# A change to a kernel

A Trainium2 kernel in raw Bass. Each change is traced through the code before it is run; then its result is given, and at the end why.

## The inputs

From the reference program:

~~~python
kernel_name = 'mk_adaln_attn_ffn_d2_seqx_r4_5018b5'
~~~

The reference program's inputs, by name, type and shape:

~~~text
x: float32 [8, 256, 256]
cond_1024: float32 [8, 256]
L0_cond_Wx: float32 [256, 1024]
L0_cond_Wh: float32 [256, 1024]
L0_cond_b: float32 [1024]
L0_attn_Wq: float32 [256, 256]
L0_attn_Wk: float32 [256, 256]
L0_attn_Wv: float32 [256, 256]
L0_attn_Wo: float32 [256, 256]
L0_cond2_Wx: float32 [256, 256]
L0_cond2_Wh: float32 [256, 256]
L0_cond2_b: float32 [256]
L0_ffn_Wm: float32 [256, 256]
L0_ffn_bm: float32 [256]
L0_ffn_expert_emb: float32 [32, 16]
L0_ffn_W1: float32 [16, 32, 128]
L0_ffn_b1: float32 [16, 128]
L0_ffn_W2: float32 [16, 128, 32]
L0_ffn_b2: float32 [16, 32]
L0_ffn_Wo: float32 [256, 256]
L0_ffn_bo: float32 [256]
L1_cond_Wx: float32 [256, 1024]
L1_cond_Wh: float32 [256, 1024]
L1_cond_b: float32 [1024]
L1_attn_Wq: float32 [256, 256]
L1_attn_bq: float32 [256]
L1_attn_Wk: float32 [256, 256]
L1_attn_bk: float32 [256]
L1_attn_Wv: float32 [256, 2048]
L1_attn_bv: float32 [2048]
L1_attn_gamma: float32 [256]
L1_attn_beta: float32 [256]
L1_cond2_W_z: float32 [256, 256]
L1_cond2_U_z: float32 [256, 256]
L1_cond2_C_z: float32 [256, 256]
L1_cond2_b_z: float32 [256]
L1_cond2_W_r: float32 [256, 256]
L1_cond2_U_r: float32 [256, 256]
L1_cond2_C_r: float32 [256, 256]
L1_cond2_b_r: float32 [256]
L1_cond2_W: float32 [256, 256]
L1_cond2_U: float32 [256, 256]
L1_cond2_C: float32 [256, 256]
L1_cond2_b: float32 [256]
L1_ffn_Wg: float32 [8, 256]
L1_ffn_routing_bias: float32 [8]
L1_ffn_W1: float32 [8, 682, 256]
L1_ffn_W2: float32 [8, 682, 256]
L1_ffn_W3: float32 [8, 256, 682]
L1_ffn_Ws1: float32 [682, 256]
L1_ffn_Ws2: float32 [682, 256]
L1_ffn_Ws3: float32 [256, 682]
~~~

## The kernel

This version passes the check below. Parts that the changes do not touch are left out, as marked.

~~~python
import math
from contextlib import ExitStack
from dataclasses import dataclass
import numpy as np
import concourse.bass as bass
from concourse import mybir
F32 = mybir.dt.float32
F16 = mybir.dt.float16
U32 = mybir.dt.uint32
ALU = mybir.AluOpType
ACT = mybir.ActivationFunctionType
AX_X = mybir.AxisListType.X
P = 128
B = 8
# ... lines 15 to 17 left out
C = 16
# ... lines 19 to 32 left out
EA = E2 + 1
# ... lines 34 to 47 left out
    return (routes if slot in (6, 8, 9, 10, 11, 14, 15) else attends if slot in (0, 2, 3, 4, 5, 7) else
            emits if slot == 1 else lambda i: False)
# ... lines 50 to 63 left out
def pipeline_one(nc, t, xs, hs1, x2d, late, qkv):
    with ExitStack() as ctx:
        def sb(name, shape, dt=F32):
            return ctx.enter_context(nc.sbuf_tensor(name, shape, dt))
        def sem(name):
            return ctx.enter_context(nc.semaphore(name))
# ... lines 70 to 210 left out
        loaded_const, rest_in, e_in, rest_hi, rest_lo, rest_row, row2_sent = (
            sem("s_" + n) for n in ("const", "rest", "e", "hi", "lo", "row", "row2"))
# ... lines 213 to 244 left out
        with ExitStack() as st:
            def stage(name, shape):
                return st.enter_context(nc.sbuf_tensor("st_" + name, shape, F32))
# ... lines 248 to 255 left out
            cleared = st.enter_context(nc.semaphore("cleared"))
# ... lines 257 to 273 left out
            block = st.enter_context(nc.Block())
            @block.sync
            def _(sp):
                for dst, src in loads[0::2]:
                    sp.dma_start(dst, src).then_inc(loaded, 16)
                sp.wait_ge(row_done, 8)
                sp.dma_start(brow[1:2, 0:G4], s_bl[0:1, 0:G4]).then_inc(row_sent, 16)
                for dst, src in first_rest[0::2]:
                    sp.dma_start(dst, src).then_inc(rest_in, 16)
                sp.wait_ge(row_sent, 16)
            @block.scalar
            def _(act):
                for dst, src in loads[1::2]:
                    act.dma_start(dst, src).then_inc(loaded, 16)
                act.dma_start(xs[:, :, LAG * CW:(LAG + 2) * CW],
                              t["x"].rearrange("(k p) n -> p k n", p=P)[:, :, 0:2 * CW]).then_inc(loaded_x, 16)
                act.wait_ge(loaded, 16 * len(loads))
                for src, hi, _lo, f in jobs():
                    act.activation(hi, src, ACT.Copy, scale=f).then_inc(hi_done, 1)
                act.wait_ge(cleared, 1)
                for a, b, f in bias_jobs():
                    act.activation(brow[0:1, a:b], s_b[0:1, a:b], ACT.Copy, scale=f).then_inc(hi_done, 1)
                for dst, src in first_rest[1::2]:
                    act.dma_start(dst, src).then_inc(rest_in, 16)
            @block.vector
            def _(dve):
                dve.memset(brow[:, :], 0.0).then_inc(cleared, 1)
                dve.memset(lh[:, :, :, :, :, :], 0.0).then_inc(cleared, 1)
                dve.memset(cl[:, :], 0.0).then_inc(cleared, 1)
                dve.memset(ones2[:, :], 1.0).then_inc(cleared, 1)
                dve.memset(x1_h[:, :, :], 0.0).then_inc(cleared, 1)
                dve.memset(v_pad[:, :, :, :], 0.0).then_inc(cleared, 1)
                for n, (src, hi, lo, f) in enumerate(jobs()):
                    dve.wait_ge(hi_done, n + 1)
                    dve.scalar_tensor_tensor(out=lo, in0=src, scalar=f, in1=hi, op0=ALU.mult,
                                             op1=ALU.subtract).then_inc(lo_done, 1)
                for n, (a, b, f) in enumerate(bias_jobs()):
                    dve.wait_ge(hi_done, NJ + n + 1)
                    dve.scalar_tensor_tensor(out=s_bl[0:1, a:b], in0=s_b[0:1, a:b], scalar=f, in1=brow[0:1, a:b],
                                             op0=ALU.mult, op1=ALU.subtract).then_inc(row_done, 1)
                dve.wait_ge(lo_done, NJ)
                dve.wait_ge(cleared, 6)
                for j in range(2):
                    dve.tensor_copy(lh[:, j, 0, :, 0, 0:B], h0e[:, j]).then_inc(lo_done, 1)
                for j, hist in enumerate((c_hh, c_hl)):
                    dve.tensor_copy(hist[:, :, CW - B:CW], h0c[:, j]).then_inc(lo_done, 1)
            @block.gpsimd
            def _(pool):
                pool.memset(xs[:, :, 0:LAG * CW], 0.0).then_inc(xs_cleared, 1)
                pool.memset(xs[:, :, (LAG + NCH) * CW:], 0.0).then_inc(xs_cleared, 1)
                pool.wait_ge(loaded_x, 16)
                pool.wait_ge(xs_cleared, 2)
        l_pe, l_turn, l_act, l_part, l_cell, l_tanh = (
            sem("l_" + n) for n in ("pe", "turn", "act", "part", "cell", "tanh"))
        l_hi, l_32, l_lo = (sem("l_" + n) for n in ("hi", "32", "lo"))
        c_pe, c_hi, c_32, c_lo = (sem("c_" + n) for n in ("pe", "hi", "32", "lo"))
        x_split, ac_copied, e_reset = (sem(n) for n in ("x_split", "ac_copied", "e_reset"))
        z_full, z_free, xy_full = sem("z_full"), sem("z_free"), sem("xy_full")
        y_full, y_free, gp_full, gp_free, v_full, v_read = (
            sem(n) for n in ("y_full", "y_free", "gp_full", "gp_free", "v_full", "v_read"))
        g_32, acc_done, e_kept = sem("g_32"), sem("acc_done"), sem("e_kept")
        nd_full, nd_read, d_max, d_inv, att_done, at_hi, at_split = (
            sem(n) for n in ("nd_full", "nd_read", "d_max", "d_inv", "att1_done", "at_hi", "at_split"))
        x1_done, x1_split, x1_kept = (sem(n) for n in ("x1_done", "x1_split", "x1_kept"))
        tk_hi, route, route_t, wt_hi = (sem(n) for n in ("tk_hi", "route", "route_t", "wt_hi"))
        om_hi, om_split, x2_done, x2_split, x2_sent = (
            sem(n) for n in ("om_hi", "om_split", "x2_done", "x2_split", "x2_sent"))
        vt_in, vt_one, vt_pe, vt_read = (sem("vt_" + n) for n in ("in", "one", "pe", "read"))
        pre_a, pre_q, pre_g, v_sum, prep_hi, prep_lo, prep_set, row_in, rows_out = (
            sem("p_" + n) for n in ("a", "q", "g", "v_sum", "hi", "lo", "set", "row_in", "rows_out"))
        n_mean, n_d, n_sq, n_var, n_va, n_sqrt, n_root, n_diag, n_spread, n_x, n_hi, n_lo = (
            sem("n_" + n) for n in ("mean", "d", "sq", "var", "va", "sqrt", "root", "diag", "spread", "x", "hi", "lo"))
        ROUTE = 2 * NH + 11
        rest_p = sem("rest_p")
# ... lines 348 to 398 left out
        with ExitStack() as st:
            pad_sent = st.enter_context(nc.semaphore("pad_sent1"))
            x_first = st.enter_context(nc.semaphore("x_first"))
            block = st.enter_context(nc.Block())
            @block.vector
            def _(dve):
                dve.tensor_copy(x_h[:, :, :], xs_at(0)).then_inc(x_first, 1)
                dve.wait_ge(x_first, 1)
                dve.tensor_tensor(x_l[:, :, :], xs_at(0), x_h[:, :, :], ALU.subtract).then_inc(x_first, 1)
            @block.tensor
            def _(pe):
                for par in range(2):
                    for j in range(4):
                        pe.matmul(lg_b[par][:, j, :, :], x1_h[:, 0, :], x1_h[:, 0, :], start=(j == 0), stop=True,
                                  skip_group_check=True)
                pe.wait_ge(x_first, 2)
                project_quad(pe, "a", 0, 0, 0, x_h, x_l, True)
            @block.sync
            def _(sp):
                sp.dma_start(x2d[:, :, NI * CW:(NI + 2) * CW], xs[:, :, 0:2 * CW]).then_inc(pad_sent, 16)
                sp.wait_ge(pad_sent, 16)
        block = ctx.enter_context(nc.Block())
        @block.sync
        def _(sp):
            k2, row = "(k p) n -> p k n", "(a n) -> a n"
            for dst, src in consts:
                sp.dma_start(dst, src).then_inc(loaded_const, 16)
            sp.dma_start(x_rest[0], x_rest[1]).then_inc(loaded_const, 16)
            for n in ("e_wx", "e_wh"):
                sp.dma_start(s_w[n], t[n].rearrange(k2, p=P)).then_inc(e_in, 16)
            for g, n in enumerate("zrh"):
                r = slice(g * D, (g + 1) * D)
                sp.dma_start(s_c[:, :, r], t["g_c" + n].rearrange(k2, p=P)).then_inc(vt_in, 16)
                sp.dma_start(s_gb[0:1, r], t["g_b" + n].rearrange(row, a=1)).then_inc(vt_in, 16)
            sp.dma_start(s_cz[:, :, :], t["cond"].rearrange(k2, p=P)).then_inc(vt_in, 16)
            sp.dma_start(late.own[:, :, :], t["k_own"]).then_inc(vt_in, 16)
            sp.dma_start(late.iota[:, :, :].rearrange("p e j -> p (e j)"), t["k_iota4"]).then_inc(vt_in, 16)
            sp.wait_ge(rest_row, len(rest_bias))
            sp.dma_start(brow[1:2, G4:BR], s_bl[0:1, G4:BR]).then_inc(row2_sent, 16)
            for i in range(LAG, NI):
                sp.wait_ge(x2_done, i - LAG + 1)
                sp.dma_start(x2d[:, :, i * CW:(i + 1) * CW], x2[:, :, :]).then_inc(x2_sent, 16)
                if i == NCH:
                    for dst, src in pre_loads:
                        sp.dma_start(dst, src).then_inc(pre_a, 16)
                    sp.wait_ge(nd_full, 2 * NCH)
                    sp.dma_start(s_q, t["l_wq"].rearrange(k2, p=P)).then_inc(pre_q, 16)
                    sp.dma_start(s_k, t["l_wk"].rearrange(k2, p=P)).then_inc(pre_q, 16)
                elif i == NCH + 1:
                    sp.wait_ge(v_sum, NSV + 1)
                    sp.dma_start(bv_dram.rearrange("(p k) -> p k", p=P), s_bv[:, :]).then_inc(row_in, 16)
                    for g, n in enumerate("zrh"):
                        r = slice(g * D, (g + 1) * D)
                        sp.dma_start(s_x[:, :, r], t["g_w" + n].rearrange(k2, p=P)).then_inc(pre_g, 16)
                        sp.dma_start(s_u[:, :, r], t["g_u" + n].rearrange(k2, p=P)).then_inc(pre_g, 16)
                    sp.wait_ge(row_in, 16)
                    sp.dma_start(s_ab[0:1, 2 * D:3 * D], bv_dram.rearrange("(a n) -> a n", a=1)).then_inc(row_in, 16)
                elif i == NCH + 2:
                    sp.wait_ge(prep_lo, NSP)
                    sp.dma_start(late.rrow[1:2, :], s_rl[0:1, :]).then_inc(rows_out, 16)
                    sp.dma_start(qkv.brow[1:2, :], s_abl[0:1, :]).then_inc(rows_out, 16)
            sp.wait_ge(rows_out, 32)
            sp.wait_ge(x2_sent, 16 * NCH)
        @block.tensor
        def _(pe):
# ... lines 464 to 704 left out
        @block.scalar
        def _(act):
# ... lines 707 to 733 left out
            def spread(i, slot):
# ... lines 735 to 744 left out
                act.activation(gs[:, n % 2], gp[:, 0:KT, :], ACT.Copy).then_inc(gp_free, 1)
            def misc(i, slot):
# ... lines 747 to 753 left out
                elif slot == 1 and attends(i):
                    act.wait_ge(v_full, i)
                    v4 = gp[:, KT:2 * KT, :].rearrange("p k n -> p (k n)").rearrange("p (j e d) -> p j e d", e=2, d=16)
                    for e in range(2):
                        last = act.activation(v_pad[:, :, e, 16 * e:16 * (e + 1)], v4[:, :, e, :], ACT.Copy, scale=1.0 / S)
                    last.then_inc(v_read, 1)
                elif slot in (4, 6) and attends(i):
# ... lines 761 to 764 left out
                    act.activation(nd[:, m], gp[:, KT:2 * KT, :], ACT.Copy).then_inc(nd_read, 1)
                if slot in (6, 9) and routes(i):
                    act.wait_ge(z_full, Z_AT[i, slot] + 1)
                    act.activation(tk_h[:, :, :], z[:, 0:KT * HALF].rearrange("p (k n) -> p k n", n=HALF), ACT.Copy,
                                   scale=1.0 / S).then_inc(tk_hi, 1)
                elif slot in (8, 10) and routes(i):
                    o = (slot - 8) // 2 * HALF
                    act.wait_ge(z_full, Z_AT[i, slot] + 1)
                    act.activation(tst[:, i % 2, :, o:o + HALF], z[:, :].rearrange("p (h n) -> p h n", n=HALF),
                                   ACT.Copy).then_inc(z_free, 1)
# ... lines 775 to 777 left out
                elif slot == 15 and routes(i):
                    act.wait_ge(z_full, Z_AT[i, slot] + 1)
                    act.activation(b2s[:, :, :], z[:, 0:D].rearrange("p (k n) -> p k n", n=CW), ACT.Copy,
                                   scale=1.0 / S).then_inc(z_free, 1)
                if slot == 10 and i < NCH - 1:
                    act.wait_ge(x_split, 3 * i + 1)
                    act.activation(x_h[:, :, :], xq[:, :, :], ACT.Copy).then_inc(x_split, 1)
            def rest_high(i, slot):
# ... lines 786 to 793 left out
                act.activation(hi, src, ACT.Copy, scale=f).then_inc(rest_hi, 1)
                if n < len(rest_bias):
                    a, b, f = rest_bias[n]
                    act.activation(brow[0:1, a:b], s_b[0:1, a:b], ACT.Copy, scale=f).then_inc(rest_hi, 1)
            def split_high(i, slot):
# ... lines 799 to 812 left out
                act.activation(hi, src, ACT.Copy, scale=f).then_inc(prep_hi, 1)
# ... lines 814 to 854 left out
            act.activation(late.ident_h[:, :], ident[:, :], ACT.Copy)
        @block.gpsimd
        def _(pool):
            def keep_e(i, part):
                a, b = ((0, (C - E0) * B), ((C - E0) * B, CW))[part]
                src = fl[:, 1, :, E0 * B:CW] if part == 0 else fl[:, 1, :, 0:E0 * B]
                pool.wait_ge(l_32, i * C + (0 if part == 0 else E0))
                pool.tensor_copy(hs1[:, :, i * CW + a:i * CW + b], src).then_inc(e_kept, 1)
            pool.memset(s_one[0:1, :], 1.0).then_inc(vt_one, 1)
            pool.memset(late.ones2[:, :], 1.0).then_inc(vt_one, 1)
            for i, slot in steps():
                if i > LAG and slot in (0, E0 - 1):
                    keep_e(i, 0 if slot == 0 else 1)
                if slot == 7 and attends(i):
                    pool.wait_ge(x1_done, i)
                    pool.tensor_copy(xs_at(i - 1), x1[:, :, :]).then_inc(x1_kept, 1)
                if slot == 12 and routes(i):
                    pool.wait_ge(route_t, i - 1)
                    pool.tensor_scalar(rt[:, 4, :, :], rt[:, 1, :, :], -1.0, 1.0, ALU.mult, ALU.add).then_inc(rest_p, 1)
                if slot == 10 and i < NCH - 1:
                    pool.wait_ge(l_pe, i * C + slot + 1)
                    pool.tensor_copy(xq[:, :, :], xs_at(i + 1)).then_inc(x_split, 1)
                    pool.wait_ge(x_split, 3 * i + 2)
                    pool.tensor_tensor(x_l[:, :, :], xq[:, :, :], x_h[:, :, :], ALU.subtract).then_inc(x_split, 1)
        @block.vector
        def _(dve):
# ... lines 881 to 886 left out
            def cell(i, slot):
                n = i * C + slot
                dve.wait_ge(l_act, n + 1)
                dve.scalar_tensor_tensor(out=pl_[:, 0, :], in0=gl[:, 32:64], scalar=1.0, in1=cl[:, :], op0=ALU.add,
                                         op1=ALU.mult).then_inc(l_part, 1)
                dve.scalar_tensor_tensor(out=pl_[:, 1, :], in0=gl[:, 0:32], scalar=1.0, in1=gl[:, 96:128], op0=ALU.add,
                                         op1=ALU.mult).then_inc(l_part, 1)
                dve.wait_ge(l_part, 2 * n + 2)
                dve.scalar_tensor_tensor(out=cl[:, :], in0=pl_[:, 0, :], scalar=0.5, in1=pl_[:, 1, :], op0=ALU.mult,
                                         op1=ALU.add).then_inc(l_cell, 1)
            def state(i, slot):
# ... lines 898 to 904 left out
                dve.scalar_tensor_tensor(out=hh, in0=o3, scalar=1.0, in1=t3, op0=ALU.add,
                                         op1=ALU.mult).then_inc(l_hi, 1)
                dve.scalar_tensor_tensor(out=f3, in0=o3, scalar=1.0, in1=t3, op0=ALU.add,
# ... lines 908 to 928 left out
            def gather(i, slot):
# ... lines 930 to 936 left out
                dve.tensor_tensor(acc[:, :, :], tmp[:, n % 2], (b2s if slot == 0 else acc)[:, :, :],
                                  ALU.add).then_inc(acc_done, 1)
            def scores(i, slot):
# ... lines 940 to 943 left out
                dve.tensor_tensor(sw[:, g % 2], z[:, :].rearrange("p (q n) -> p q n", n=CW),
                                  near[:, :].unsqueeze(1).to_broadcast([P, 4, CW]), ALU.mult).then_inc(z_free, 1)
# ... lines 946 to 959 left out
            def routing(i, slot):
                r = ROUTE * (i - 2)
                if slot == 11:
# ... lines 963 to 969 left out
                    dve.tensor_tensor(rt[:, 0, :, :], lg[:, :, :], m8[:, :, 0].unsqueeze(2).to_broadcast([P, NH, E1]),
                                      ALU.subtract).then_inc(route, 1)
                elif slot == 12:
# ... lines 973 to 977 left out
                    io = iota[:, :].unsqueeze(1).to_broadcast([P, NH, E1])
                    for j in range(2):
                        dve.tensor_tensor(rt[:, 2 + j, :, :], io, idf[:, :, j].unsqueeze(2).to_broadcast([P, NH, E1]),
                                          ALU.is_equal).then_inc(route, 1)
                    dve.wait_ge(route, r + CHOSEN + 2)
                    dve.tensor_tensor(rt[:, 2, :, :], rt[:, 2, :, :], rt[:, 3, :, :], ALU.add).then_inc(route, 1)
                elif slot == 13:
# ... lines 985 to 987 left out
                    dve.scalar_tensor_tensor(out=rt[:, 6, :, :], in0=rt[:, 1, :, :], scalar=1.0, in1=rt[:, 5, :, :],
                                             op0=ALU.add, op1=ALU.mult).then_inc(route, 1)
                    dve.wait_ge(route, r + CHOSEN + 5)
                    dve.tensor_reduce(sm[:, 0, :], rt[:, 6, :, :], AX_X, ALU.add).then_inc(route, 1)
# ... lines 992 to 995 left out
                    dve.tensor_tensor(wts[:, :, :], rt[:, 7, :, :], sm[:, 1, :].unsqueeze(2).to_broadcast([P, NH, E1]),
                                      ALU.mult).then_inc(route, 1)
            def misc(i, slot):
# ... lines 999 to 1001 left out
                if slot == 1 and emits(i):
                    z_wait()
                    dve.wait_ge(x2_sent, 16 * (i - LAG))
                    dve.scalar_tensor_tensor(out=x2[:, :, :], in0=z3, scalar=1.0 / S, in1=xs_at(i - LAG),
                                             op0=ALU.mult, op1=ALU.add).then_inc(x2_done, 1)
# ... lines 1007 to 1010 left out
                elif slot == 7 and attends(i):
                    z_wait()
                    dve.wait_ge(x1_kept, i - 1)
                    dve.scalar_tensor_tensor(out=x1[:, :, :], in0=z3, scalar=1.0 / S, in1=xs_at(i - 1),
                                             op0=ALU.mult, op1=ALU.add).then_inc(x1_done, 1)
# ... lines 1016 to 1057 left out
            def prepare(i, slot):
# ... lines 1059 to 1061 left out
                if 0 <= n < NSV:
                    k, r = n // 4, slice(n % 4 * D // 4, (n % 4 + 1) * D // 4)
                    dve.tensor_reduce(s_v[:, k, r], s_v8[:, k, r, :], AX_X, ALU.add).then_inc(v_sum, 1)
# ... lines 1065 to 1069 left out
                if n == 2:
                    dve.tensor_reduce(s_bv[:, :], s_b8[:, :, :], AX_X, ALU.add).then_inc(v_sum, 1)
# ... lines 1072 to 1079 left out
            def norm_center(u):
                c, n = UNITS[u]
                dve.wait_ge(n_mean, u + 1)
                dve.tensor_tensor(xn(c, n), xn(c, n), xy[0][:, 0:n * CW].unsqueeze(1).to_broadcast([P, KT, n * CW]),
                                  ALU.subtract).then_inc(n_d, 1)
            def norm_root(r):
# ... lines 1086 to 1095 left out
                dve.scalar_tensor_tensor(out=y, in0=yy, scalar=1.5, in1=y, op0=ALU.add,
# ... lines 1097 to 1102 left out
            def norm_diag(p):
# ... lines 1104 to 1106 left out
                dve.tensor_tensor(diag[p % 2].rearrange("p (u n) -> p u n", n=P),
                                  ident[:, :].unsqueeze(1).to_broadcast([P, 2, P]),
                                  root[:, 2 * p:2 * p + 2].unsqueeze(2).to_broadcast([P, 2, P]),
# ... lines 1110 to 1120 left out
            def norm_low(p):
                for k in range(KT):
                    dve.wait_ge(n_hi, KT * p + k + 1)
                    dve.scalar_tensor_tensor(out=halves(p, 1, k), in0=by_batch(xt[p % 2][:, k, :]),
                                             scalar=beta[:, k:k + 1], in1=halves(p, 0, k), op0=ALU.add,
                                             op1=ALU.subtract).then_inc(n_lo, 1)
            for i, slot in steps():
# ... lines 1128 to 1165 left out
                if (i, slot) == (0, 15):
                    vz = z[:, 0:6 * B].rearrange("p (m b) -> p m b", b=B)
                    dve.wait_ge(vt_pe, 6)
                    dve.tensor_scalar(late.vt_h[:, :, :], vz, S, None, ALU.mult).then_inc(vt_read, 1)
                    dve.wait_ge(vt_read, 1)
                    dve.scalar_tensor_tensor(out=late.vt_l[:, :, :], in0=vz, scalar=S, in1=late.vt_h[:, :, :],
# ... lines 1172 to 1189 left out
NG = NT // GM
# ... lines 1191 to 1202 left out
def attention_two(nc, t, hs1, attd, x2d, m12_h, m12_l, late, qkv, att_sent, m3_staged):
    with ExitStack() as ctx:
        def sb(name, shape, dt=F32):
            return ctx.enter_context(nc.sbuf_tensor(name, shape, dt))
        def sem(name):
            return ctx.enter_context(nc.semaphore(name))
# ... lines 1209 to 1225 left out
        pj_full, pj_hi, pj_lo = (sem(n) for n in ("pj_full", "pj_hi", "pj_lo"))
        sc_pe, neg_max, exp_done, t_pe, pt_hi, pt_lo, pv_pe = (
            sem(n) for n in ("sc_pe", "neg_max", "exp_done", "t_pe", "pt_hi", "pt_lo", "pv_pe"))
        r_done, att_done = sem("r_done"), sem("att_done")
        rooms = carve(qkv)
        xps = pj[:, :, :].rearrange("p s n -> p (s n)")[:, 0:D]
        rows_in, rows_out, x_tr, x_out, early, early_att = (
            sem("first_" + n) for n in ("in", "out", "tr", "x", "rinv", "att"))
        rinv0, att0 = sb("rinv0", [P, 1]), sb("att0", [P, HV])
        m_stage = [sb(f"m_stage{j}", [P, NT // 3, P]) for j in range(2)]
        m_staged = [sem(f"m_staged{j}") for j in range(2)]
        m_split = sem("m_split")
        m_set = sem("m_set")
        scale_m = sb("scale_m", [P, NT // 3])
        block = ctx.enter_context(nc.Block())
        @block.gpsimd
        def _(pool):
            THIRD = NT // 3
            work = [(m, k, u) for m in range(2) for k in range(KT) for u in range(3)]
            def load(n):
                m, k, u = work[n]
                pool.dma_start(m_stage[n % 2][:, :, :],
                               t[("m_w1", "m_w2")[m]][k * P:(k + 1) * P, u * THIRD:(u + 1) * THIRD, :])\
                    .then_inc(m_staged[n % 2], 16)
            load(0)
            load(1)
            pool.memset(scale_m[:, :], S / 2).then_inc(m_set, 1)
            pool.wait_ge(m_set, 1)
            for n, (m, k, u) in enumerate(work):
                hi, lo = (v[:, m, k, u * THIRD:(u + 1) * THIRD, :] for v in (m12_h, m12_l))
                pool.wait_ge(m_staged[n % 2], 16 * (n // 2 + 1))
                w = m_stage[n % 2][:, :, :]
                pool.tensor_tensor(w, w, scale_m[:, :].unsqueeze(2).to_broadcast([P, THIRD, P]), ALU.mult).then_inc(m_split, 1)
                pool.wait_ge(m_split, 3 * n + 1)
                pool.tensor_copy(hi, w).then_inc(m_split, 1)
                pool.wait_ge(m_split, 3 * n + 2)
                pool.tensor_tensor(lo, w, hi, ALU.subtract).then_inc(m_split, 1)
                if n + 2 < len(work):
                    pool.wait_ge(m_split, 3 * n + 3)
                    load(n + 2)
        @block.sync
        def _(sp):
            rows = attd[0:B * T * D].rearrange("(b h s p j) -> b p h s j", h=NH, s=TT, p=P, j=HV)
            for b in range(B):
                if b == B - 1:
                    sp.wait_ge(early_att, 1)
                    sp.dma_start(rows[b, :, 0:1, 0, :], att0[:, :].unsqueeze(1)).then_inc(rows_out, 16)
                    sp.dma_start(rooms["x2r"], x2d[:, :, LAG * CW:(LAG + 1) * CW]).then_inc(rows_in, 16)
                    for n in range(4):
                        sp.dma_start(down_piece(hs1, n), t["m_w3"][:, GM * n:GM * (n + 1), :]).then_inc(m3_staged[n], 16)
                    sp.wait_ge(rows_out, 16)
                    sp.wait_ge(att_sent, 16 * TT * b)
                    for bb in range(B):
                        o = bb * T * D
                        sp.dma_start(rooms["attr"][bb * C:(bb + 1) * C, :],
                                     attd[o:o + C * D].rearrange("(t d) -> t d", d=D)).then_inc(rows_in, 16)
                    sp.wait_ge(rows_in, 16 * (B + 1))
                sp.wait_ge(att_done, b + 1)
                for s_ in range(TT):
                    sp.dma_start(rows[b, :, :, s_, :], att[:, :, s_, :]).then_inc(att_sent, 16)
        @block.tensor
        def _(pe):
            def project(b, j, half):
                bank = pj_bank(b, j)
                if half == 0 and b > 0:
                    pe.wait_ge(pj_lo, 3 * b + j)
                o = bank[:, half, :]
                r = slice(half * P, (half + 1) * P)
                every = slice(0, T)
                if j < 2:
                    n = "qk"[j]
                    pe.matmul(o, brow[:, j * D + half * P:j * D + (half + 1) * P], ones2[:, :], start=(half == 0),
# ... lines 1298 to 1300 left out
                else:
                    pe.matmul(o, ones2[:, 0:P], brow[:, 2 * D:3 * D], start=(half == 0), stop=False,
# ... lines 1303 to 1306 left out
                if half == 1:
# ... lines 1308 to 1355 left out
            for j in range(3):
                for half in range(2):
                    project(0, j, half)
            scores(0)
            for g in range(GH + 2):
# ... lines 1361 to 1367 left out
                for j, half in PROJECT_AT.get(h, ()):
                    if b + 1 < B:
                        project(b + 1, j, half)
# ... lines 1371 to 1376 left out
        @block.scalar
        def _(act):
            def flat(a):
                return a.rearrange("p k n -> p (k n)")
            def exps(g):
                b, h = g // NH, g % NH
                act.wait_ge(neg_max, g + 1)
                if g >= 2:
                    act.wait_ge(t_pe, g - 1)
                if h == 0 and b >= 2:
                    act.wait_ge(r_done, b - 1)
                for s_ in range(TT):
                    act.activation(prob[:, g % 2, s_, :], sc[g % 4][:, s_, :], ACT.Exp, bias=nmax[:, g % 4, s_:s_ + 1],
                                   accum_out=sums[:, b % 2, h, s_:s_ + 1]).then_inc(exp_done, 1)
            def high(g):
                act.wait_ge(t_pe, g + 1)
                if g >= 2:
                    act.wait_ge(pv_pe, g - 1)
                act.activation(flat(pt_h[:, g % 2]), flat(pt[g % 2][:, :, :]), ACT.Copy).then_inc(pt_hi, 1)
            def projected(b, j):
                act.wait_ge(pj_full, 3 * b + j + 1)
                if b >= 2 and j < 2:
                    act.wait_ge(sc_pe, 4 * (b - 1))
                elif b >= 2:
                    act.wait_ge(pv_pe, NH * (b - 1))
                act.activation(flat((q_h, k_h, v_h)[j][b % 2][:, :, :]), flat(pj_bank(b, j)[:, :, :]), ACT.Copy,
                               scale=PJ_SCALE[j]).then_inc(pj_hi, 1)
            act.activation(first_exp[:, :], ident[:, 0:1], ACT.Exp)
            for j in range(3):
                projected(0, j)
            for g in range(GH + 1):
                b, h = g // NH, g % NH
                if g < GH:
                    exps(g)
                if g >= 1:
                    high(g - 1)
                if h in HIGH_AT and b + 1 < B:
                    projected(b + 1, HIGH_AT[h])
        @block.vector
        def _(dve):
# ... lines 1417 to 1435 left out
            def finish(b):
# ... lines 1437 to 1440 left out
                dve.tensor_tensor(att[:, :, :, :].rearrange("p h s j -> p (h s) j"),
                                  po[:, :, :, :].rearrange("p h s j -> p (h s) j"),
                                  rinv[:, :, :].rearrange("p h s -> p (h s)").unsqueeze(2)
                                  .to_broadcast([P, NH * TT, HV]), ALU.mult).then_inc(att_done, 1)
# ... lines 1445 to 1472 left out
            dve.tensor_tensor(x0.rearrange("p k (t b) -> p k t b", b=B),
                              xps.rearrange("p (k b t) -> p k t b", k=KT, b=B),
                              rooms["x2r"].rearrange("p k (t b) -> p k t b", b=B), ALU.add).then_inc(x_out, 1)
# ... lines 1476 to 1502 left out
def pipeline_two(nc, t, arena, attd, x2d, m12_h, m12_l, late, qkv, att_sent, m3_staged, out):
    with ExitStack() as ctx:
        def sb(name, shape, dt=F32):
            return ctx.enter_context(nc.sbuf_tensor(name, shape, dt))
        def sem(name):
            return ctx.enter_context(nc.semaphore(name))
        m3_h, m3_l = sb("m3_h", [P, NT, D], F16), sb("m3_l", [P, NT, D], F16)
        gx_w, gu_w, wg, vt_h, vt_l = late.gx_w, late.gu_w, late.wg, late.vt_h, late.vt_l
        rrow, ones2, ident_h, own, iota = late.rrow, late.ones2, late.ident_h, late.own, late.iota
        ident = qkv.ident
        th, a32 = (qkv.w[:, 3 * j:3 * j + 3].rearrange("p j k n -> p (j k n)").bitcast(F32)
                   .rearrange("p (u n) -> p u n", u=2) for j in range(2))
        def x3(c):
            return arena[:, :, c * CW:(c + 1) * CW]
        rooms = carve(qkv)
        g_h, gx_h, gx_l, attr, x2r, outc, uw, wb, a_h, a_l, acc = (
            rooms[n] for n in ("g_h", "gx_h", "gx_l", "attr", "x2r", "outc", "uw", "wb", "a_h", "a_l", "acc"))
        g_hh, g_hl = g_h[:, 0], g_h[:, 1]
# ... lines 1521 to 1526 stand in the diff
        zc, zm = sb("zc", [P, 16]), sb("zm", [P, 16])
        lg = sb("lg3", [P, E2])
        m8 = sb("m83", [P, 8])
        i8 = sb("i83", [P, 8], U32)
        idf = sb("idf3", [P, TOP2])
        eq = sb("eq", [P, E2, TOP2])
        rt = sb("rt3", [P, 7, E2])
        sm = sb("sm3", [P, 3])
        wts = sb("wts3", [P, EA])
        wt_h, wt_l = sb("wt3_h", [EA, P], F16), sb("wt3_l", [EA, P], F16)
        g_b = [ctx.enter_context(nc.psum_tensor(f"g_b{h}", [P, 512], F32)) for h in range(2)]
        p1 = [ctx.enter_context(nc.psum_tensor(f"p1{h}", [P, 512], F32)) for h in range(2)]
        p2 = [ctx.enter_context(nc.psum_tensor(f"p2{h}", [P, 512], F32)) for h in range(2)]
        po = ctx.enter_context(nc.psum_tensor("po3", [P, 2, D], F32))
        z = ctx.enter_context(nc.psum_tensor("z3", [P, 512], F32))
        zr_pe, zr_added, zr_act, u_pe, u_added, u_act, low_clear = (
            sem(n) for n in ("zr_pe", "zr_added", "zr_act", "u_pe", "u_added", "u_act", "low_clear"))
        rh_hi, rh_32, rh_lo, z_parts, z_mix, h_new, h_hi, h_lo = (
# ... lines 1545 to 1550 stand in the diff
        m3_hi, m3_lo = sem("m3_hi_done"), sem("m3_lo_done")
        rows_in, out_sent = sem("rows_in"), sem("out_sent")
        RIN = 16 * (B + 1)
        NR = 13
        GATES = 8 * 6 * B
        def gates(slot, m, n):
            o = (slot % 8 * 6 + m) * B
            return g_b[slot // 8][:, o:o + n * B]
        def with_low(slot, m, n):
            main = gates(slot, m, n)
            step = GATES - slot % 8 * 6 * B
            return bass.AP(tensor=main.tensor, offset=main.offset, ap=[list(main.ap[0]), [step, 2], [1, n * B]])
        def steps():
            return [(i, slot) for i in range(NCH + 2) for slot in range(C if i <= NCH else 4)]
        def group(i, slot, lag):
            n = (i - 1) * NG + slot - lag
            return n if 0 <= n < NEG else None
        def scans(i):
# ... lines 1569 to 1579 stand in the diff
                w = (lambda k, m=m: gx_w[0][:, k, m * P:(m + 1) * P], lambda k, m=m: gx_w[1][:, k, m * P:(m + 1) * P])
                r = slice(half * HALF, (half + 1) * HALF)
                last = split_matmul(pe, o, w, (lambda k: gx_h[:, k, r], lambda k: gx_l[:, k, r]), False)
            return last
        def piece(n):
            tiles = slice(GM * n, GM * (n + 1))
            return down_piece(arena, n), m3_h[:, tiles, :], m3_l[:, tiles, :]
        def load_row(queue, c, b, done):
            o = c * (C * D) + b * T * D
            queue.dma_start(attr[b * C:(b + 1) * C, :],
                            attd[o:o + C * D].rearrange("(t d) -> t d", d=D)).then_inc(done, 16)
        def load_x2(queue, c, done):
            queue.dma_start(x2r[:, :, :], x2d[:, :, (c + LAG) * CW:(c + LAG + 1) * CW]).then_inc(done, 16)
        def load_piece(queue, n):
# ... lines 1594 to 1603 left out
        def add_rows(dve, dst):
            return dve.tensor_tensor(dst.rearrange("p k (t b) -> p k t b", b=B),
                                     z[:, 0:D].rearrange("p (k b t) -> p k t b", k=KT, b=B),
                                     x2r[:, :, :].rearrange("p k (t b) -> p k t b", b=B), ALU.add)
        with ExitStack() as st:
            cleared = st.enter_context(nc.semaphore("f_cleared"))
            block = st.enter_context(nc.Block())
            @block.gpsimd
            def _(pool):
                for tl in (g_hh, g_hl):
                    pool.memset(tl[:, 1, :, CW - B:CW], 0.0)
                pool.memset(h32[:, :], 0.0)
                pool.memset(zeros[:, :], 0.0)
                pool.memset(wts[:, 0:E2], 0.0)
# ... lines 1618 to 1624 stand in the diff
            sp.wait_ge(att_sent, 16 * TT * B)
            load_rows(sp, 1, rows_in)
            for n in range(4, NG):
                sp.wait_ge(m3_lo, 2 * (n - 3))
                load_piece(sp, n)
            for c in range(2, NCH):
                sp.wait_ge(x3_done, c - 1)
                load_rows(sp, c, rows_in)
                if c >= 3:
                    sp.wait_ge(out_done, c - 2)
                    sp.dma_start(out[:, :, (c - 3) * CW:(c - 2) * CW], outc[:, :, :]).then_inc(out_sent, 16)
            for c in range(NCH - 3, NCH):
                sp.wait_ge(out_done, c + 1)
                sp.dma_start(out[:, :, c * CW:(c + 1) * CW], outc[:, :, :]).then_inc(out_sent, 16)
            sp.wait_ge(out_sent, 16 * NCH)
        @block.tensor
        def _(pe):
# ... lines 1642 to 1644 left out
            def zr_gates(i, slot):
                n = i * C + slot
                par, r = state_at(i, slot)
                if n > 0:
                    pe.wait_ge(h_hi, n)
                    pe.wait_ge(low_clear, n)
# ... lines 1651 to 1690 left out
            def down(i, slot):
# ... lines 1692 to 1698 left out
                for j in range(GM):
# ... lines 1700 to 1703 left out
                    half = (n // NG * EA + e) % 2
                    for x, w in ((a_h, m3_h), (a_h, m3_l), (a_l, m3_h)):
                        last = pe.matmul(po[:, half, :], x[:, n % 2, r], w[:, tl, :],
# ... lines 1707 to 1725 left out
                elif slot == 6:
                    pe.wait_ge(rows_in, RIN * (i + 1))
                    last = turn_rows(pe)
                elif slot == 8:
                    pe.wait_ge(route, NR * i)
                    last = pe.matmul(z[0:EA, 0:P], wts[:, :], ident[:, :], is_transpose=True, start=True, stop=True,
                                     skip_group_check=True)
                elif slot == 10:
                    for j in range(GM):
                        for wt in (wt_h, wt_l):
                            last = pe.matmul(z[:, j * P:(j + 1) * P], own[:, j, :], wt[:, :],
                                             start=(j == 0 and wt is wt_h), stop=(wt is wt_l), skip_group_check=True)
                last.then_inc(z_full, 1)
            for i, slot in steps():
# ... lines 1740 to 1752 stand in the diff
                    candidate(i, slot)
                if (i, slot) == (1, 2):
                    pe.wait_ge(m3_lo, 2 * NG)
                down(i, slot)
        @block.scalar
        def _(act):
            def reset_gates(i, slot):
                act.wait_ge(zr_added, i * C + slot + 1)
                act.activation(zr[:, :], zr_sum[:, :], ACT.Tanh, scale=0.5 / S).then_inc(zr_act, 1)
            def candidate(i, slot):
# ... lines 1763 to 1768 stand in the diff
                    return
                act.wait_ge(a_done, n + 1)
                if n >= 2:
                    act.wait_ge(w3_pe, n - 1)
                act.activation(a_h[:, n % 2, :], a32[:, n % 2, :], ACT.Copy).then_inc(a_hi, 1)
            def silu(i, slot):
                n = group(i, slot, 0)
                if n is None:
                    return
                act.wait_ge(hid_pe, n + 1)
                if n >= 2:
                    act.wait_ge(a_done, n - 1)
                act.activation(th[:, n % 2, :], p1[n % 2][:, 0:GM * CW], ACT.Silu, scale=1.0 / S).then_inc(th_act, 1)
            act.activation(cand[:, 0:1], wts[:, 0:1], ACT.Silu)
            for i, slot in steps():
                if scans(i):
                    reset_gates(i, slot)
                high(i, slot)
                if i == 0:
                    act.wait_ge(m3_staged[slot % 4], 16 * (slot // 4 + 1))
                    staged, hi, _lo = piece(slot)
                    act.activation(hi, staged, ACT.Copy, scale=S).then_inc(m3_hi, 1)
                if slot == 8 and 1 <= i <= NCH:
                    act.wait_ge(z_full, Z3_AT[i, slot] + 1)
                    act.activation(wt_h[:, :], z[0:EA, 0:P], ACT.Copy, scale=S).then_inc(wt_hi, 1)
# ... lines 1794 to 1799 stand in the diff
                if slot == 10 and 1 <= i <= NCH:
                    act.wait_ge(z_full, Z3_AT[i, slot] + 1)
                    if i > 1:
                        act.wait_ge(uw_done, i - 1)
                    act.activation(wb[:, :], z[:, 0:GM * CW], ACT.Copy).then_inc(z_free, 1)
        @block.vector
        def _(dve):
            def swiglu(i, slot):
                n = group(i, slot, 1)
                if n is None:
                    return
                weighted = n % NG == REM
                dve.wait_ge(th_act, n + 1)
                if weighted:
                    dve.wait_ge(z_free, Z3_AT[n // NG + 1, 10] + 1)
# ... lines 1815 to 1827 left out
            def add_expert(i, slot):
# ... lines 1829 to 1839 left out
                else:
                    dve.scalar_tensor_tensor(out=acc[:, :], in0=po[:, k % 2, :], scalar=wts[:, e:e + 1], in1=acc[:, :],
                                             op0=ALU.mult, op1=ALU.add).then_inc(po_free, 1)
            def misc(i, slot):
# ... lines 1844 to 1850 left out
                elif slot == 1 and routing:
                    dve.max(m8[:, :], lg[:, :]).then_inc(route, 1)
                    dve.wait_ge(route, r + 1)
                    dve.tensor_tensor(rt[:, 0, :], lg[:, :], m8[:, 0:1].to_broadcast([P, E2]),
# ... lines 1855 to 1858 left out
                elif slot == 2 and routing:
                    dve.wait_ge(route, r + 4)
                    dve.tensor_tensor(eq[:, :, :], iota[:, :, :], idf[:, :].unsqueeze(1).to_broadcast([P, E2, TOP2]),
                                      ALU.is_equal).then_inc(route, 1)
                    dve.wait_ge(route, r + 5)
                    dve.tensor_reduce(rt[:, 2, :], eq[:, :, :], AX_X, ALU.add).then_inc(route, 1)
                    dve.wait_ge(route, r + 6)
                    dve.wait_ge(tanh_done, i)
                    dve.tensor_scalar(rt[:, 4, :], rt[:, 1, :], -1.0, 1.0, ALU.mult, ALU.add).then_inc(route, 1)
                    dve.scalar_tensor_tensor(out=rt[:, 6, :], in0=rt[:, 1, :], scalar=1.0, in1=rt[:, 2, :], op0=ALU.add,
# ... lines 1869 to 1874 left out
                    dve.tensor_reduce(sm[:, 0:1], rt[:, 3, :], AX_X, ALU.add).then_inc(route, 1)
# ... lines 1876 to 1880 left out
                elif (i, slot) in Z3_AT and slot == 3:
# ... lines 1882 to 1884 left out
                    dve.tensor_tensor(outc[:, :, :], z[:, 0:D].rearrange("p (k n) -> p k n", n=CW), x3(c),
                                      ALU.add).then_inc(out_done, 1)
# ... lines 1887 to 1901 left out
            def add_low(out, slot, m, n):
                return dve.tensor_reduce(out, with_low(slot, m, n).rearrange("p u n -> p n u"), AX_X, ALU.add)
# ... lines 1904 to 1909 left out
            def candidate_sum(i, slot):
# ... lines 1911 to 1914 left out
                add_low(cand_sum[:, :], slot, 4, 2).then_inc(u_added, 1)
            def reset_product(i, slot):
# ... lines 1917 to 1921 left out
                dve.scalar_tensor_tensor(out=rh[:, 0], in0=r3, scalar=1.0, in1=h3, op0=ALU.add,
                                         op1=ALU.mult).then_inc(rh_hi, 1)
                dve.scalar_tensor_tensor(out=rh32[:, :].rearrange(kb, b=B), in0=r3, scalar=1.0, in1=h3,
                                         op0=ALU.add, op1=ALU.mult).then_inc(rh_32, 1)
# ... lines 1926 to 1929 left out
            def new_state(i, slot):
                n = i * C + slot
                dve.wait_ge(u_act, n + 1)
                dve.scalar_tensor_tensor(out=zm[:, :], in0=zr[:, 0:16], scalar=1.0, in1=cand[:, :], op0=ALU.add,
# ... lines 1934 to 1937 left out
                dve.scalar_tensor_tensor(out=hh, in0=zc[:, :].rearrange(kb, b=B), scalar=-0.5,
                                         in1=zm[:, :].rearrange(kb, b=B), op0=ALU.mult, op1=ALU.add).then_inc(h_hi, 1)
                dve.scalar_tensor_tensor(out=h32[:, :], in0=zc[:, :], scalar=-0.5, in1=zm[:, :], op0=ALU.mult,
                                         op1=ALU.add).then_inc(h_new, 1)
# ... lines 1942 to 1944 left out
            def m3_low(n, half):
                r = slice(half * P, (half + 1) * P)
                if half == 0:
# ... lines 1948 to 1951 left out
            for i, slot in steps():
                if scans(i):
                    reset_sum(i, slot)
                swiglu(i, slot)
                if scans(i):
# ... lines 1957 to 1959 left out
                if scans(i):
# ... lines 1961 to 1967 left out
                if scans(i):
# ... lines 1969 to 1974 left out
class LateWeights:
# ... lines 1976 to 1979 left out
    vt_h: object
    vt_l: object
# ... lines 1982 to 1995 left out
def build_kernel(nc, t, out):
    x2d = nc.dram_tensor("x2_dram", (P, KT, (NI + 2) * CW), F32).ap()
    attd = nc.dram_tensor("attention_dram", ((B * T + 2 * C) * D,), F32).ap()
    with nc.sbuf_tensor("hs1", [P, KT, (NI + 1) * CW + B], F32) as hs1, ExitStack() as ctx:
        def sb(name, shape, dt=F16):
            return ctx.enter_context(nc.sbuf_tensor(name, shape, dt))
        gxu_w = sb("gxu_w", [P, 4, KT, G3])
        late = LateWeights(gx_w=[gxu_w[:, p] for p in range(2)], gu_w=[gxu_w[:, 2 + p] for p in range(2)],
                           gxu_w=gxu_w,
                           wg=[sb(f"wg{p}", [P, KT, E2]) for p in range(2)],
                           vt_h=sb("vt_h", [P, 6, B]), vt_l=sb("vt_l", [P, 6, B]), rrow=sb("rrow", [2, E2]),
# ... lines 2007 to 2083 left out
~~~

## The check

Each version is built for the chip and then run in the instruction-level simulator with its race detector on. The run must end, and the outputs must be finite and agree with the reference within bounds. A version can fail by a data race, a semaphore race, a deadlock, NaN or inf, wrong values, a read of memory that it has not written, or a refusal by the build. The simulator fills memory that was never written with NaN and refuses most reads of bytes that still belong to an earlier tile.

## Change 1, to the kernel above

~~~diff
--- before.py
+++ after.py
@@ -1521,6 +1521,7 @@
         zr, zr_sum = sb("zr", [P, 32]), sb("zr_sum", [P, 32])
         cand, cand_sum = sb("cand", [P, 16]), sb("cand_sum", [P, 16])
         zeros = sb("zeros", [P, 6 * B])
+        vt32 = sb("vt32", [P, 6 * B])
         h32 = sb("h32", [P, 16])
         rh32 = sb("rh32", [P, 16])
         rh = sb("rh", [P, 2, KT, B], F16)
@@ -1545,6 +1546,7 @@
             sem(n) for n in ("rh_hi", "rh_32", "rh_lo", "z_parts", "z_mix", "h_new", "h_hi3", "h_lo3"))
         hid_pe, th_act, uw_done, a_done, a_hi, a_lo, w3_pe, po_free = (
             sem(n) for n in ("hid_pe", "th_act", "uw_done", "a_done", "a_hi3", "a_lo3", "w3_pe", "po_free"))
+        preset = sem("preset")
         z_full, z_free = sem("z_full3"), sem("z_free3")
         route, tanh_done, wt_hi = (sem(n) for n in ("route3", "tanh3", "wt_hi3"))
         x3_done, x3_split, out_done = (sem(n) for n in ("x3_done", "x3_split", "out_done"))
@@ -1569,11 +1571,11 @@
             return i < NCH
         def summed(n):
             return n // NG * EA + sum(g < n % NG for g in DONE_AT)
-        def project_half(pe, half):
+        def project_half(pe, half, preset):
             first = True
             for m in range(6):
                 o = g_b[half][:, 0:GATES].rearrange("p (s m b) -> p s m b", m=6, b=B)[:, :, m, :]
-                for v in (vt_h, vt_l):
+                for v in () if preset else (vt_h, vt_l):
                     pe.matmul(o, ident_h[:, :], v[:, m, :].unsqueeze(1).to_broadcast([P, 8, B]), start=first,
                               stop=False, skip_group_check=True)
                     first = False
@@ -1618,7 +1620,12 @@
                 pool.memset(wts[:, E2:EA], 1.0 / S).then_inc(cleared, 1)
             @block.tensor
             def _(pe):
-                project_half(pe, 0)
+                project_half(pe, 0, False)
+            @block.vector
+            def _(dve):
+                flat = "p m b -> p (m b)"
+                dve.tensor_tensor(vt32[:, :], vt_h[:, :, :].rearrange(flat), vt_l[:, :, :].rearrange(flat),
+                                  ALU.add).then_inc(cleared, 1)
         block = ctx.enter_context(nc.Block())
         @block.sync
         def _(sp):
@@ -1740,13 +1747,12 @@
                 if scans(i):
                     zr_gates(i, slot)
                     if slot == 2:
-                        if i > 0:
-                            pe.wait_ge(low_clear, i * C)
-                        project_half(pe, 1)
+                        pe.wait_ge(preset, 2 * i + 1)
+                        project_half(pe, 1, True)
                     if slot == 12 and scans(i + 1):
                         pe.wait_ge(x3_split, 2 * (i + 1))
-                        pe.wait_ge(low_clear, i * C + 8)
-                        project_half(pe, 0)
+                        pe.wait_ge(preset, 2 * i + 2)
+                        project_half(pe, 0, True)
                 misc(i, slot)
                 hidden(i, slot)
                 if scans(i):
@@ -1763,6 +1769,13 @@
                 act.wait_ge(u_added, i * C + slot + 1)
                 act.activation(cand[:, :], cand_sum[:, :], ACT.Tanh, scale=1.0 / S).then_inc(u_act, 1)
                 act.activation(g_b[slot // 8][:, GATES:GATES + 6 * B], zeros[:, :], ACT.Copy).then_inc(low_clear, 1)
+            def preset_gates(i, half):
+                if half == 0:
+                    act.wait_ge(u_added, i * C + 8)
+                elif i > 0:
+                    act.wait_ge(u_added, i * C)
+                act.activation(g_b[half][:, 0:GATES].rearrange("p (s n) -> p s n", s=8),
+                               vt32[:, :].unsqueeze(1).to_broadcast([P, 8, 6 * B]), ACT.Copy).then_inc(preset, 1)
             def high(i, slot):
                 n = group(i, slot, 1)
                 if n is None:
@@ -1794,6 +1807,10 @@
                 if scans(i):
                     candidate(i, slot)
                 silu(i, slot)
+                if slot == 0 and scans(i):
+                    preset_gates(i, 1)
+                if slot == 10 and scans(i + 1):
+                    preset_gates(i, 0)
                 if slot == 1 and 1 <= i <= NCH:
                     act.wait_ge(route, NR * (i - 1) + 2)
                     act.activation(rt[:, 1, :], rt[:, 0, :], ACT.Tanh, scale=0.5).then_inc(tanh_done, 1)
~~~

### Trace

1. The diff, hunk by hunk.
   - 1521: adds the SBUF tensor `vt32`, `[P, 48]` F32, 192 bytes per partition.
   - 1545: adds the semaphore `preset`.
   - 1571: `project_half` gains a flag that skips the twelve identity matmuls carrying `start=first`; it touches `g_b[half]`.
   - 1618: the setup block calls `project_half(pe, 0, False)`, and VectorE fills `vt32`, incrementing `cleared`.
   - 1740: PE waits on `preset` instead of `low_clear` at slots 2 and 12, and passes `True`.
   - 1763: `preset_gates` has ScalarE write `vt32` into `g_b[half]` columns 0:384, incrementing `preset`.
   - 1794: ScalarE calls it at slot 0 (half 1) and slot 10 (half 0).

2. Is `vt32` written before it is read, by a legal instruction? `dve.tensor_tensor(vt32[:, :], vt_h..., vt_l..., ALU.add)` has two SBUF inputs of 6*8 = 48 elements, both starting at partition 0. `vt_h` and `vt_l` were already read by PE in this same setup block. The reader is ScalarE in the next `nc.Block()`, the boundary that already separates the `g_hh` and `zeros` memsets from their readers. Neither printed use of `cleared` is a wait, so its two incrementing engines cannot confuse one. The space total cannot be formed; growth is 192 bytes.

3. Does the name `preset` clash? In `project_half` the parameter is a Python bool; in `preset_gates` and in the PE loop it is the semaphore. `for v in () if preset else (vt_h, vt_l)` parses as a conditional expression. With True the inner loop is empty.

4. Do the counts on `preset` meet?
   - i=0: ScalarE at slot 0 calls `preset_gates(0, 1)` with no wait, giving 1. PE at slot 2 waits for `2*0+1 = 1`.
   - ScalarE at slot 10 waits `u_added >= 8`; its own `candidate(0, 10)` has already waited for 11. The count becomes 2, and PE at slot 12 waits for 2.
   - Middle trip i=3: the counts are 7 and 8, and PE waits for 7 and 8.
   - Last i=NCH-1: slot 0 gives 2i+1. `scans(i + 1)` is False on both engines, so slot 10 and slot 12 both drop out.
   ScalarE is the only incrementer. No cycle appears: the slot 10 preset needs only slot 7's sums, long before PE's slot 12.

5. Could the preset collide with PE or VectorE in the bank? Half 0 at slot 10: `u_added >= i*C+8` says the candidate sums of slots 0 to 7 are finished, each behind its PE matmuls. PE and VectorE are then in bank half 1 for slots 8 to 15, and PE re-enters half 0 only after `preset >= 2i+2`. Half 1 at slot 0 of i>0: `u_added >= i*C` covers slot 15 of the previous chunk, while slots 0 to 7 use half 0 and PE enters half 1 only at slot 2 behind `preset`. At i=0 the setup touches `g_b[0]` only. The removed `low_clear` waits are also covered: those clears precede the preset on ScalarE, and `zr_gates` waits `low_clear >= n`. No race is found here.

6. Is the ScalarE write legal? The output is fp32 PSUM as `[P, 8, 48]`, 384 columns within a 512-column bank. The source is a broadcast SBUF tensor. The Trainium skill's PSUM page allows 4-byte writes from ScalarE, so this closes.

7. Does accumulation onto the preset work? The Trainium skill's PSUM page says ScalarE writes neither set nor clear the written bits, and that a matmul without the first flag adds where the bit is set and overwrites where it is clear. The remaining `split_matmul(..., False)` accumulated on top of the vt matmuls before, so it carries no start.
   - Half 0: `project_half(pe, 0, False)` issues `start=first` once and then writes all six m over eight slots, so the bits of columns 0:384 are set. No later start clears them. Presets for i>=1 are therefore added to correctly.
   - Its low columns 384:432 have clear bits at n=0, so the first write overwrites. Later, ScalarE's `zeros` copy after each slot 0 to 7 provides a zero base. Half 0 works.

8. What sets or clears the bits of half 1? Its first projection is now `project_half(pe, 1, True)` at i=0, slot 2, and that issues no start matmul. The setup block projects half 0 only. In the printed code nothing else opens `g_b[1]` with a start. Its bits are thus whatever the last user of that physical bank left: the eight banks `g_b`, `p1`, `p2`, `po`, `z` reuse those of the closed attention phase.

9. Follow both cases for slots 8 to 15 of chunk 0.
   - Bits clear in 0:384: the first gx matmul overwrites the preset, and the condition term `vt32` vanishes from the gates.
   - Bits set in 0:384: the preset survives, and the low columns 384:432 decide. `low_clear` writes `g_b[slot // 8]`, so slots 0 to 7 zero only half 0; half 1's low columns are first zeroed after slot 8. At slot 8 the low products reach columns that nothing in this phase wrote. With set bits they add to leftover attention data, and `with_low` at slot 8 (step 384 - 0) folds that sum into the gates. Previously the start of `project_half(pe, 1)` cleared those bits, and slot 8 overwrote.
   For the gate values, only bits set in 0:384 together with clear bits (or zero data) in 384:432 would be harmless.

10. Can that harmless mix be established? The attention phase's PSUM declarations are left out, so the last user of this bank is not shown. A bank fully written by fp32 matmuls has all bits set and takes the low-column fault; a bank last opened narrowly, or by 2-byte transposes, takes the overwritten-preset fault. The leftovers are finite results of completed matmuls, since the earlier phase ran to its end. The damaged gates feed `new_state`, and the recurrence carries the error forward from slot 8 of chunk 0.

11. Weighing: ordering, counts and legality close. The deciding fault is the missing bit reset in `g_b[1]`, met at i=0 from slot 8 and present on every schedule. No race or wait depends on it, so the run should end with finite but wrong gates. A refusal of the stale low columns as another tensor's data is the less likely way for the same fault to appear. The forecast is wrong values.

Verdict before the run: it gives wrong values (chance of passing: 9 in 100).

### Result

The version read memory that it had not written, or went out of bounds.

~~~text
RuntimeError: Attempt to read data for psum tensor g_b1 (id: 18) accessed memory that's potentially conflicting with
  - sc1 (line 1220, 
~~~

## Trying a fix

Steps 8 and 9 found it: `g_b1` gets no start matmul in this phase, so its written bits and low columns are still those of `sc1` (line 1220, where the message is cut). The setup block can open the bank and set the bits of columns 0:384 only.

~~~diff
--- before.py
+++ after.py
@@ -1622,4 +1622,7 @@
             def _(pe):
                 project_half(pe, 0, False)
+                pe.matmul(g_b[1][:, 0:GATES].rearrange("p (s n) -> p s n", s=8), ident_h[:, :],
+                          vt_h[:, :, :].rearrange("p m b -> p (m b)").unsqueeze(1).to_broadcast([P, 8, 6 * B]),
+                          start=True, stop=False, skip_group_check=True)
             @block.vector
             def _(dve):
~~~

The new matmul clears the bank's bits and sets those of columns 0:384, so later products add to the preset. Columns 384:432 stay clear, so slot 8 overwrites them as it once did. The block boundary puts the matmul before ScalarE's preset. No count or space changes. Remaining risks are the matmul's three-dimensional 384-column pattern and ordering that rests on the boundary alone; both have close precedents. Chance of passing: 86 in 100.

The patched version passed the check.

The run confirms that opening `g_b[1]` with one start matmul in the setup block is enough for the check; the version was not run on a chip. The patch cures the fault for the low columns and for the preset's bits alike, though one run cannot separate the two. It gives back one PE matmul at setup and keeps every ScalarE preset. The printed code shows no other bank that lost its start.

## Why change 1 failed

The deciding rule is on the Trainium skill's PSUM page: a ScalarE write leaves the written bits alone, and a matmul without the first flag adds where a bit is set and overwrites where it is clear. Before the change, the start in `project_half(pe, 1)` at slot 2 cleared the whole bank's bits, low columns included. On a chip, old scores would be folded into the gates where those bits are set (not run).

The trace in hindsight. Steps 8 and 9 found the fault; step 11 chose the wrong symptom. It ranked "A refusal of the stale low columns as another tensor's data" as less likely, without weighing the check's own sentence: the simulator "refuses most reads of bytes that still belong to an earlier tile". In the set-bits case of step 9 that refusal would come at the add, before any wrong gate can reach an output. The cut message names neither the columns nor the instruction, and the gate matmuls inside `zr_gates` are left out. That the refused read is the low-column add of slot 8 is therefore inferred from steps 8 and 9 and from `with_low`. Step 10's remark that the leftovers are finite therefore did not lead to wrong values.

The clear-bits case would lose the preset in columns 0:384. The failing run stopped at a refused read, so it does not show that case. The patched version excludes it, because its start matmul covers all 384 columns and sets their bits.

To carry over. When a change replaces the start matmul of a reused PSUM bank by an engine write, check every column that later matmuls add to, including those the new write does not cover. Where the engine write is to be added to, a matmul must have set the bits; elsewhere the bits must be clear, or the data zero and written through this same tensor. In this simulator most reads of bytes that still belong to an earlier tensor are refused before they can give wrong values.
